# A change to a kernel

A Trainium2 kernel in raw Bass. Each change is traced through the code before it is run; then its result is given, and at the end why.

## The inputs

From the reference program:

~~~python
kernel_name = 'mk_vit_tower_d1_tok_img768_r4_a7be16'
~~~

The reference program's inputs, by name, type and shape:

~~~text
x: float32 [64, 3, 224, 224]
L0_tok_ln1_g: float32 [768]
L0_tok_ln1_b: float32 [768]
L0_tok_W: float32 [768, 192]
L0_tok_b: float32 [192]
L0_tok_ln2_g: float32 [192]
L0_tok_ln2_b: float32 [192]
L0_attn_w_qkv: float32 [576, 192]
L0_attn_b_qkv: float32 [576]
L0_attn_w_proj: float32 [192, 192]
L0_attn_b_proj: float32 [192]
L0_ffn_ln1_g: float32 [192]
L0_ffn_ln1_b: float32 [192]
L0_ffn_in_w: float32 [576, 192]
L0_ffn_in_b: float32 [576]
L0_ffn_out_w: float32 [192, 192]
L0_ffn_out_b: float32 [192]
L0_ffn_mlp_w1: float32 [192, 768]
L0_ffn_mlp_b1: float32 [768]
L0_ffn_mlp_w2: float32 [768, 192]
L0_ffn_mlp_b2: float32 [192]
L0_ffn_ln2_g: float32 [192]
L0_ffn_ln2_b: float32 [192]
L0_ffn_gate_w: float32 [4, 192]
L0_ffn_gate_b: float32 [4]
L0_ffn_exp_w1: float32 [4, 192, 768]
L0_ffn_exp_b1: float32 [4, 768]
L0_ffn_exp_w2: float32 [4, 768, 192]
L0_ffn_exp_b2: float32 [4, 192]
~~~

## The kernel

This version passes the check below. Parts that the changes do not touch are left out, as marked.

~~~python
import itertools
from contextlib import ExitStack
import concourse.bass as bass
from concourse import mybir
ALU = mybir.AluOpType
ACT = mybir.ActivationFunctionType
AX = mybir.AxisListType
F32 = mybir.dt.float32
F16 = mybir.dt.float16
EPS = 1e-5
WSCALE = 16.0
RSQRT_OPS = 2
COUNT_NAMES = itertools.count()
def wait(eng, sem, value):
    if not isinstance(value, int) or value > 0:
        eng.wait_ge(sem, value)
# ... lines 17 to 23 left out
        for sem, value in counts:
# ... lines 25 to 29 left out
        for sem, value in known:
            wait(eng, sem, value)
def attention_phase(nc, block, layers, patch_args, heads=12):
    n_tok, dim = layers[0][0].shape
    name = "a"
    NL = len(layers)
# ... lines 36 to 39 left out
    NU = NL * UL
# ... lines 41 to 43 left out
    tail = dim - 128
# ... lines 45 to 60 left out
        return nc.dram_tensor(f"{name}_{label}", shape, dt, kind="Internal").ap()
    qk_scr = scratch("qk", (2, 2, 3, dim, unit_t), F16)
    inv_scr = scratch("recip", (SUMS, half_t), F32)
    with ExitStack() as ctx:
        def sb(label, shape, dt):
            return ctx.enter_context(nc.sbuf_tensor(f"{name}_{label}", shape, dt))
        def ps(label, shape, dt=F32):
            return ctx.enter_context(nc.psum_tensor(f"{name}_{label}", shape, dt))
        def sem(label):
            return ctx.enter_context(nc.semaphore(f"{name}_{label}"))
# ... lines 71 to 76 left out
        ident = sb("ident", [128, 128], F32)
        lo_mask = sb("lo_mask", [128, 1], F32)
# ... lines 79 to 84 left out
        wf = sb("wf", [128, 2, 3 * dim], F32)
        wh = [sb(f"wh{i}", [128, 2, 3 * dim], F16) for i in range(NL)]
        wl = [sb(f"wl{i}", [128, 2, 3 * dim], F16) for i in range(NL)]
# ... lines 88 to 96 left out
        gcol = sb("gcol", [128, 2], F32)
        bcol = sb("bcol", [128, 2], F32)
# ... lines 99 to 101 left out
        mv = sb("mv", [half_t, 4, 2], F32)
# ... lines 103 to 118 left out
        w_in = [sem(f"w_in{i}") for i in range(NL)]
# ... lines 120 to 131 left out
        xn_s = sem("xn_s")
# ... lines 133 to 173 left out
        USES = {
# ... lines 175 to 178 left out
        def last_reader(use, step):
            order = [u for u in USES if BANK[u] == BANK[use]]
            for back in range(1, 4 * len(order)):
                at = order.index(use) - back
                _, kind, s, per_unit, this = USES[order[at % len(order)]]
# ... lines 184 to 394 left out
        def gpsimd_program(pool, patches):
# ... lines 396 to 437 left out
            def scale_tokens(u, b, layer):
                at, var = scale_ops(u, layer), mv[:, :, 1]
                scale, shift = scales[b], shifts[b]
# ... lines 441 to 459 left out
            def norm_tokens(u, b, layer):
                at, n, scale, shift = scale_ops(u, layer), 1 + layer, scales[b], shifts[b]
# ... lines 462 to 495 left out
        def scalar_program(act, patches):
# ... lines 497 to 618 left out
            def high_rows(u, b, m, layer):
                for which in range(2):
                    wait(act, scr_s[which], 64 * (u - 1))
                wait(act, qk_s, QB * u + m + 1)
                act.activation(qkh[b][:, m, :], misc[BANK[f"QK{m}"]][:, 0:unit_t], ACT.Identity,
                               bias=bq16[layer][:, m:m + 1]).then_inc(qh_s, 1)
# ... lines 625 to 647 left out
        def vector_program(dve, patches):
# ... lines 649 to 820 left out
            def low_rows(u, b, m, layer):
                for which in range(2):
                    wait(dve, scr_s[which], 64 * (u - 1))
                wait(dve, qh_s, QB * u + m + 1)
                dve.scalar_tensor_tensor(out=qkl[b][:, m, :], in0=misc[BANK[f"QK{m}"]][:, 0:unit_t],
                                         scalar=bq16[layer][:, m:m + 1], in1=qkh[b][:, m, :],
                                         op0=ALU.add, op1=ALU.subtract).then_inc(ql_s, 1)
# ... lines 828 to 838 left out
        def tensor_program(pe, patches):
# ... lines 840 to 852 left out
            def bias_products():
                pe.wait_ge(w_f[1], W_READY[1])
                for m in range(QB):
                    cs = slice(m * 128, (m + 1) * 128)
# ... lines 857 to 999 left out
            def rows(bank, u, b, m, layer):
                wait(pe, xl_s, 2 * (u + 1))
                cs = slice(m * 128, (m + 1) * 128)
# ... lines 1003 to 1015 left out
            def turn_rows(bank, u, part):
                if part == 0:
                    wait(pe, xn_s, NORM * u + 4)
                else:
                    wait(pe, xn_s, NORM * (u + 1))
                for t in range(4):
                    at = bank[:, t * half_t:(t + 1) * half_t]
                    if part == 0:
                        ins = pe.transpose(at, xn[:, t, 0:128], ident[0:half_t, 0:half_t])
                    else:
                        ins = pe.transpose(at, xn[:, t, 128:256], ident[0:half_t, 0:half_t])
                ins.then_inc(xt_s, 1)
# ... lines 1028 to 1090 left out
        ins = pe.matmul(out, lhs, rhs, start=(i == 0), stop=(i == len(terms) - 1))
    return ins
def tokenize_phase(nc, outer, block, img, dst, ln1_g, ln1_b, w, bias, ln2_g, ln2_b, told,
# ... lines 1094 to 1099 left out
    R = G_IMG * G_ROWS
# ... lines 1101 to 1104 left out
    feats, dim = w.shape
    KT = feats // 128
    line = patch * side
    UPG = cols // 2
    NU = n_groups * UPG
    half = feats // 2
    assert n_img % G_IMG == 0 and KT % 2 == 0
    with ExitStack() as ctx:
        def sb(label, shape, dt):
            return ctx.enter_context(nc.sbuf_tensor(f"t_{label}", shape, dt))
        def ps(label, shape, dt=F32):
            return ctx.enter_context(nc.psum_tensor(f"t_{label}", shape, dt))
        def sem(label):
            return outer.enter_context(nc.semaphore(f"t_{label}"))
        rows = [nc.alloc_sbuf_tensor_at("t_rows0", [R, chans, line], F32, offset=told["rows0"]), sb("rows1", [R, chans, line], F32)]
        ident = sb("ident", [128, 128], F32)
        ones = sb("ones", [128, R], F32)
        wraw = sb("wraw", [128, KT, dim], F32)
        wf = sb("wf", [128, KT, dim], F32)
        wh = sb("wh", [128, KT, dim], F16)
        wl = sb("wl", [128, KT, dim], F16)
        gcol = sb("gcol", [128, KT], F32)
        bcol = sb("bcol", [128, KT], F32)
        g16 = sb("g16", [128, KT], F32)
# ... lines 1129 to 1138 left out
        mv = [sb(f"mv{i}", [R, 4, 2], F32) for i in range(2)]
        rstd = [sb(f"rstd{i}", [R, 4], F32) for i in range(3)]
# ... lines 1141 to 1152 left out
        consts, w_in, col_in, row_in, w_ok, bp_s = sem("consts"), sem("w_in"), sem("col_in"), sem("row_in"), sem("w_ok"), sem("bp_s")
        rows_in = [sem(f"rows_in{i}") for i in range(2)]
        st_s, mv_s, norm_s = sem("st_s"), sem("mv_s"), sem("norm_s")
        xn_s, tr_s, xh_s, xl_s = sem("xn_s"), sem("tr_s"), sem("xh_s"), sem("xl_s")
# ... lines 1157 to 1207 left out
        def _(pool):
# ... lines 1209 to 1224 left out
            def step(s, kinds):
# ... lines 1226 to 1231 left out
                if "A" in kinds or "C" in kinds:
                    at = NORM * (s - FIRST)
                    cs = slice(0 if "A" in kinds else 2, 4 if "C" in kinds else 2)
# ... lines 1235 to 1250 left out
        def _(act):
# ... lines 1252 to 1266 left out
            def step(s, kinds):
                if "B" in kinds:
# ... lines 1269 to 1271 left out
                    for t in range(2):
                        wait(act, norm_s, NORM * (u + 1))
                        wait(act, tr_s, 2 * (u - 1) + t + 1)
                        act.activation(xn[t][:].rearrange("r (a x) -> r a x", x=patch), patches(rows[gb], 2 * v + t), ACT.Identity,
                                       scale=rstd[u % 3][:, t:t + 1], bias=shift[u % 3][:, t:t + 1]).then_inc(xn_s, 1)
# ... lines 1277 to 1282 left out
            def normalise(u, b):
                wait(act, norm_s, NORM * (u - FIRST + 1))
                wait(act, out_s[u % YN], 16 * (u // YN))
                for t in range(2):
                    act.activation(yn[u % YN][:, t, :], yp[b][0:R, t * dim:(t + 1) * dim], ACT.Identity,
                                   scale=rstd[u % 3][:, 2 + t:3 + t], bias=shift[u % 3][:, 2 + t:3 + t]).then_inc(yn_s, 1)
# ... lines 1289 to 1344 left out
        def _(pe):
# ... lines 1346 to 1352 left out
            def step(s, kinds):
                if "B" in kinds:
                    u = s + 1
                    for t in range(2):
                        wait(pe, xn_s, 2 * u + t + 1)
# ... lines 1358 to 1362 left out
                if "C" in kinds:
                    u, b = s, s % 2
                    for t in range(2):
# ... lines 1366 to 1368 left out
                        ins = products(pe, yp[b][0:R, t * dim:(t + 1) * dim],
                                       [(x[b][t][:, k, :], m[:, k, :]) for k in range(KT) for x, m in ((xh, wh), (xh, wl), (xl, wh))]
# ... lines 1371 to 1373 left out
def ffn_phase(nc, x3, h1, out, mlp, experts, ln_g, ln_b, gate_w, gate_b):
    n_tok, dim = x3.shape
    hid = mlp[0].shape[1]
    n_exp = experts[0].shape[0]
    NF = n_exp + 1
    P = 128
    T = 2 * P
    NU = n_tok // T
    CH = hid // P
    tail = dim - P
    MLP = n_exp
    LAYERS = [n_exp, 0, 1, 2, 3]
# ... lines 1386 to 1392 stand in the diff
    first_unit = [sum(sizes[:b]) for b in range(len(sizes))]
    NB = len(sizes)
    assert sum(sizes) == NU and n_exp == 4 and n_tok % T == 0 and CH == 6
    assert all(u % RING + n <= RING for u, n in zip(first_unit, sizes))
# ... lines 1397 to 1399 left out
    w1s = [experts[0][e] for e in range(n_exp)] + [mlp[0]]
    w2s = [experts[2][e] for e in range(n_exp)] + [mlp[2]]
# ... lines 1402 to 1408 stand in the diff
        def sem(label):
            return ctx.enter_context(nc.semaphore(f"f_{label}"))
        ident = sb("ident", [P, P], F32)
        lo_mask = sb("lo_mask", [P, 1], F32)
        row_mask = sb("row_mask", [P, 1], F32)
        ones = sb("ones", [P, P], F16)
        before = sb("before", [P, P], F16)
        w1f = [sb(f"w1f{i}", [P, 2, hid], F32) for i in range(2)]
        w2f = [sb(f"w2f{i}", [P, CH, dim], F32) for i in range(2)]
        w1h = sb("w1h", [P, NF, 2, hid], F16)
        w1l = sb("w1l", [P, NF, 2, hid], F16)
        w2h = sb("w2h", [P, NF, CH, dim], F16)
        w2l = sb("w2l", [P, NF, CH, dim], F16)
        b1c = sb("b1c", [P, NF, CH], F32)
        b2f = sb("b2f", [P, NF, dim], F32)
        b2h = sb("b2h", [P, NF, dim], F16)
        b2r = sb("b2r", [P, NF, dim], F16)
# ... lines 1426 to 1430 left out
        gcol = sb("gcol", [P, 2], F32)
        bcol = sb("bcol", [P, 2], F32)
# ... lines 1433 to 1439 stand in the diff
        place = sb("place", [P, T], F32)
        id_col = sb("id_col", [P, 4], F16)
        tile_no = sb("tile_no", [P, NT], F32)
# ... lines 1443 to 1447 left out
        x4 = [sb(f"x4_{i}", [P, 2, dim], F32) for i in range(3)]
        acc = [sb(f"acc{i}", [P, 2, dim], F32) for i in range(3)]
        stats = sb("stats", [P, 2, 6], F32)
# ... lines 1451 to 1457 stand in the diff
        hl = [sb(f"hl{i}", [P, CH, T], F16) for i in range(2)]
# ... lines 1459 to 1471 left out
        free_no = sb("free_no", [P, 4, n_exp], F32)
# ... lines 1473 to 1479 stand in the diff
        pad_at = sb("pad_at", [P, n_exp], I32)
# ... lines 1481 to 1485 left out
        past = sb("past", [P, n_exp, NT], F32)
        expert_f = sb("expert_f", [P, NT], F32)
# ... lines 1488 to 1503 stand in the diff
        small_in = sem("small_in")
        b1_in = sem("b1_in")
        w_sc = sem("w_sc")
        w_hi = sem("w_hi")
        w_lo = sem("w_lo")
# ... lines 1509 to 1525 left out
        xn_s = sem("xn_s")
        tm_s = sem("tm_s")
# ... lines 1528 to 1535 left out
        sc_s = [sem(f"sc_s{i}") for i in range(4)]
# ... lines 1537 to 1540 left out
        freed_s = sem("freed_s")
        mine_s = sem("mine_s")
# ... lines 1543 to 1552 stand in the diff
        ehl_s = sem("ehl_s")
        e2_s = sem("e2_s")
# ... lines 1555 to 1557 left out
        XN, PRE, POST = 3, 11, 6
# ... lines 1559 to 1564 left out
        W_DMAS = 4
        n_small = 2 * NF - 1 + 2 + 2 * 3
        N_CONST = 27
        def prep_step(n):
            return 3 * n
        @block.sync
        def _(sp):
            def load_weights(n):
# ... lines 1573 to 1578 stand in the diff
                sp.dma_start(w2f[n % 2][:], w2s[f].rearrange("(c p) e -> p c e", p=P)).then_inc(w_in[n % 2], 16)
            def load_unit(u):
# ... lines 1581 to 1588 left out
            for f in [MLP, *range(n_exp)]:
                sp.dma_start(b1c[:, f, :], b1s[f].rearrange("(c p) -> p c", p=P), allow_slow_non_contiguous=True).then_inc(b1_in if f == MLP else small_in, 16)
            load_unit(1)
            sp.wait_ge(consts, 4)
            for f in range(NF):
                sp.dma_start(b2f[0:2, f, :], b2s[f].partition_broadcast(2)).then_inc(small_in, 16)
            sp.dma_start(graw[:], gate_w).then_inc(small_in, 16)
            sp.dma_start(gb[:], gate_b.partition_broadcast(P)).then_inc(small_in, 16)
            for col, vec in ((gcol, ln_g), (bcol, ln_b)):
                v = vec.rearrange("(p o) -> p o", o=1)
                sp.dma_start(col[:, 0:1], v[0:P]).then_inc(small_in, 16)
                for part in range(2):
                    sp.dma_start(col[part * tail:(part + 1) * tail, 1:2], v[P:dim]).then_inc(small_in, 16)
            load_weights(1)
# ... lines 1603 to 1609 stand in the diff
                sp.dma_start(o_rows[:, 2 * u:2 * u + 2, :], acc[u % 3][:]).then_inc(out_s, 16)
            for s in range(NU + 2):
                if s + 2 < NU:
                    load_unit(s + 2)
                for n in range(2, NF):
                    if s == prep_step(n) - 2:
                        load_weights(n)
                if s >= 2:
                    store(s - 2)
# ... lines 1619 to 1625 stand in the diff
                sp.wait_ge(sc_s[j], 16 * NU)
# ... lines 1627 to 1635 stand in the diff
        def _(pool):
            pool.memset(ident[:], 0.0).then_inc(consts, 1)
            pool.memset(lo_mask[:], -1.0).then_inc(consts, 1)
            pool.wait_ge(consts, 2)
            pool.affine_select(out=ident[:], in_=ident[:], compare_op=ALU.not_equal, fill=1.0, base=0,
                               pattern=[[-1, P]], channel_multiplier=1).then_inc(consts, 1)
            pool.memset(lo_mask[0:64, :], 0.0).then_inc(first_s, 1)
# ... lines 1643 to 1652 left out
            pool.memset(zrows[:], 0.0).then_inc(consts, 1)
            pool.memset(zero16[:], 0.0).then_inc(consts, 1)
            pool.memset(xr[:], 0.0).then_inc(consts, 1)
            pool.memset(padrows[:], 0.0).then_inc(consts, 1)
# ... lines 1657 to 1666 left out
            pool.iota(zrows[:, :, ID], pattern=[[P, 2]], base=0, channel_multiplier=1, allow_small_or_imprecise_dtypes=True).then_inc(consts, 1)
            pool.iota(choice[:], pattern=[[1, 2], [0, n_exp]], base=0, channel_multiplier=0, allow_small_or_imprecise_dtypes=True).then_inc(consts, 1)
            pool.iota(region[:], pattern=[[CAP, n_exp]], base=0, channel_multiplier=0, allow_small_or_imprecise_dtypes=True).then_inc(consts, 1)
            pool.iota(expert_no[:], pattern=[[1, n_exp]], base=0, channel_multiplier=0, allow_small_or_imprecise_dtypes=True).then_inc(consts, 1)
            pool.iota(place[:], pattern=[[1, T]], base=0, channel_multiplier=0, allow_small_or_imprecise_dtypes=True).then_inc(consts, 1)
            pool.iota(tile_no[:], pattern=[[1, NT]], base=0, channel_multiplier=0, allow_small_or_imprecise_dtypes=True).then_inc(consts, 1)
            pool.iota(unit_ends[:], pattern=[[T, NU]], base=0, channel_multiplier=0, allow_small_or_imprecise_dtypes=True).then_inc(consts, 1)
            def scatter(u, tiles):
                b = batch_of[u]
                wait(pool, idx_s, b + 1)
                for t in tiles:
                    for c in range(2):
# ... lines 1679 to 1685 stand in the diff
                if due:
                    scatter(done, (0,))
                if 2 <= s < NU + 2:
                    u = s - 2
                    wait(pool, mv_s, 2 * (u + 1))
                    wait(pool, xn_s, XN * u)
                    rsqrt(pool, rsqrt_s, u * RSQRT_OPS, mv[:, :, 1], rstd[:], eps[:], minus_half[:])
# ... lines 1693 to 1702 left out
            for i in range(NT):
# ... lines 1704 to 1707 left out
                for t in range(2):
                    pool.indirect_dma_start(out, bass.IndirectOffsetOnAxis(ap=idg[i % 3][:, t:t + 1], axis=0), yo[i % 3][:, t, :], None,
                                            compute_op=ALU.add).then_inc(add_s[t], 16)
        @block.scalar
        def _(act):
# ... lines 1713 to 1725 stand in the diff
                wait(act, p1_s, 3 * (u - 1))
                act.copy(mh[u % 2][:].rearrange("p a t -> p (a t)"), tx[:, 0:2 * T]).then_inc(mh_s, 1)
            def hidden(u, pair):
# ... lines 1729 to 1732 left out
                    wait(act, p2_s, 2 * (u - 1))
                for c in (2 * pair, 2 * pair + 1):
# ... lines 1735 to 1740 stand in the diff
                for part in range(2):
                    act.activation(xf[:, part, :], tm[:, part * T:(part + 1) * T], ACT.Identity,
                                   scale=gcol[:, part:part + 1], bias=bcol[:, part:part + 1]).then_inc(xf_s, 1)
# ... lines 1744 to 1746 left out
            for s in range(NU + 6):
                if 1 <= s <= NU:
                    hidden(s - 1, 2)
                for n in range(1, NF):
                    if s == prep_step(n):
                        high_parts(n)
# ... lines 1753 to 1758 stand in the diff
                if s < NU:
                    hidden(s, 1)
                if s == 0:
                    small_parts()
                if s - 5 in batch_end:
                    b = batch_end[s - 5]
# ... lines 1765 to 1776 stand in the diff
                wait(act, ehl_s, q - 2)
                for c in (2 * pair, 2 * pair + 1):
# ... lines 1779 to 1793 stand in the diff
            def small_parts():
                dve.memset(sel[:], 0.0).then_inc(w_sc, 1)
# ... lines 1796 to 1799 left out
                dve.scalar_tensor_tensor(out=b2r[:], in0=b2h[:], scalar=row_mask[:, 0:1], in1=b2f[:],
                                         op0=ALU.mult, op1=ALU.add).then_inc(g_f, 1)
# ... lines 1802 to 1811 stand in the diff
                dve.tensor_tensor(ml[u % 2][:, 0, :], tx[:, 0:T], mh[u % 2][:, 0, :], ALU.subtract).then_inc(ml_s, 1)
                dve.scalar_tensor_tensor(out=ml[u % 2][:, 1, :], in0=mh[u % 2][:, 1, :], scalar=lo_mask[:, 0:1], in1=tx[:, T:2 * T],
                                         op0=ALU.mult, op1=ALU.add).then_inc(ml_s, 1)
            def low_hidden(u, pair):
                if pair == 0:
                    wait(dve, p2_s, 2 * (u - 1))
                wait(dve, hh_s, CH * u + 2 * (pair + 1))
                wait(dve, hf_s, CH * u + 2 * (pair + 1))
                dve.tensor_tensor(hl[u % 2][:, 2 * pair:2 * pair + 2, :], hf[pair][:], hh[u % 2][:, 2 * pair:2 * pair + 2, :],
                                  ALU.subtract).then_inc(hl_s, 1)
            def residual(u):
                wait(dve, p2_s, 2 * (u + 1))
                wait(dve, xn_s, XN * (u - 2))
                wait(dve, x_in[u % 4], 48 * (u // 4 + 1))
                dve.scalar_tensor_tensor(out=x4[u % 3][:], in0=p2[u % 2][:, 0:2 * dim].rearrange("p (t d) -> p t d", t=2),
                                         scalar=1.0 / WSCALE, in1=xin[u % 4][:, :, 0:dim],
                                         op0=ALU.mult, op1=ALU.add).then_inc(x4_s, 1)
                dve.wait_ge(x4_s, u + 1)
                for t in range(2):
                    dve.bn_stats(stats[:, t, :], x4[u % 3][:, t, :]).then_inc(st_s, 1)
                wait(dve, rsqrt_s, RSQRT_OPS * u)
                wait(dve, out_s, 16 * (u - 2))
                dve.tensor_tensor(acc[u % 3][:], x4[u % 3][:], hres[u % 4][:], ALU.add).then_inc(acc_s, 1)
                dve.wait_ge(st_s, 2 * (u + 1))
                dve.memset(spacer[:], 0.0)
# ... lines 1837 to 1855 stand in the diff
                m, at = 2 * sizes[b], PRE * b
                four = [P, m, n_exp, n_exp]
# ... lines 1858 to 1864 left out
                dve.tensor_tensor(ge[:, 0:m], ge[:, 0:m], below[:].unsqueeze(1).to_broadcast(four), ALU.mult).then_inc(route, 1)
                dve.tensor_tensor(gt[:, 0:m], gt[:, 0:m], above[:].unsqueeze(1).to_broadcast(four), ALU.mult).then_inc(route, 1)
# ... lines 1867 to 1877 left out
                dve.scalar_tensor_tensor(out=clg[:, 0:m], in0=rank[:, 0:m], scalar=2.0, in1=lg[:, 0:m], op0=ALU.is_lt, op1=ALU.mult).then_inc(route, 1)
# ... lines 1879 to 1881 left out
                dve.scalar_tensor_tensor(out=dlg[:, 0:m], in0=csum[:, 0:m].to_broadcast([P, m, n_exp]), scalar=-0.5, in1=lg[:, 0:m],
                                         op0=ALU.mult, op1=ALU.add).then_inc(route, 1)
# ... lines 1884 to 1913 left out
            def free_marks(k):
                e, t = k // 4, k % 4
                wait(dve, freed_s, k - 3)
                dve.tensor_scalar(free_oh[k % 4][:], place[:], free_no[:, t, e:e + 1], None, ALU.is_equal).then_inc(mark_s, 1)
# ... lines 1918 to 1923 left out
            for s in range(NU + 7):
# ... lines 1925 to 1930 left out
                for n in range(1, NF):
                    if s == prep_step(n):
# ... lines 1933 to 1939 left out
                if s < NU:
# ... lines 1941 to 1946 stand in the diff
                        free_numbers()
# ... lines 1948 to 1956 left out
            steps = [P, n_exp, NT]
            dve.wait_ge(idx_s, NB)
            dve.tensor_tensor(count[:], last, region[:], ALU.subtract).then_inc(tab_s, 1)
            dve.tensor_copy(pad_at[:], last).then_inc(tab_s, 1)
            dve.wait_ge(free_s, 4)
            dve.tensor_tensor(padid[:], free_id[:], ids[:, 0:2].unsqueeze(2).to_broadcast([P, 2, n_exp]), ALU.subtract).then_inc(tab_s, 1)
# ... lines 1963 to 1967 left out
            dve.tensor_tensor(padid[:], padid[:], few[:].unsqueeze(1).to_broadcast([P, 2, n_exp]), ALU.mult).then_inc(tab_s, 1)
# ... lines 1969 to 1974 left out
            dve.tensor_scalar(skip[:], tiles[:], -float(T), float(CAP), ALU.mult, ALU.add).then_inc(tab_s, 1)
# ... lines 1976 to 1982 left out
            dve.tensor_reduce(expert_f[:].unsqueeze(2), past[:, 0:SPARE].rearrange("p e i -> p i e"), AX.X, ALU.add).then_inc(tab_s, 1)
            dve.wait_ge(tab_s, 15)
            dve.tensor_tensor(past[:], past[:], skip[:].unsqueeze(2).to_broadcast(steps), ALU.mult).then_inc(tab_s, 1)
# ... lines 1986 to 1989 left out
            dve.scalar_tensor_tensor(out=row_f[:], in0=tile_no[:], scalar=float(T), in1=row_f[:], op0=ALU.mult, op1=ALU.add).then_inc(tab_s, 1)
# ... lines 1991 to 2004 stand in the diff
                    wait(dve, e2_s, 2 * (i - 1))
                wait(dve, ehf_s, CH * i + 2 * (pair + 1))
                dve.tensor_copy(hh[i % 2][:, cs, :], hf[pair][:]).then_inc(ehh_s, 1)
                dve.wait_ge(ehh_s, 3 * i + pair + 1)
                dve.tensor_tensor(hl[i % 2][:, cs, :], hf[pair][:], hh[i % 2][:, cs, :], ALU.subtract).then_inc(ehl_s, 1)
            def weigh(i):
                wait(dve, xg_s[i % 3], 16 * (i // 3 + 1))
# ... lines 2012 to 2019 stand in the diff
                wait(dve, e2_s, 2 * (i + 1))
                wait(dve, gate_s, i + 1)
# ... lines 2022 to 2028 stand in the diff
                if i >= 2:
                    weighted(i - 2)
                if 1 <= i <= NT:
# ... lines 2032 to 2039 stand in the diff
        def _(pe):
            pe.wait_ge(consts, 3)
            def small_parts():
                pe.wait_ge(consts, N_CONST)
                pe.wait_ge(small_in, 16 * n_small)
                pe.transpose(pg[:, 0:n_exp], graw[:, 0:P], ident[0:n_exp, 0:n_exp])
                pe.transpose(pg[0:tail, n_exp:2 * n_exp], graw[:, P:dim], ident[0:n_exp, 0:n_exp]).then_inc(g_t, 1)
            def turn_tokens(u):
                wait(pe, x_in[u % 4], 48 * (u // 4 + 1))
                wait(pe, ml_s, 2 * u)
                for part in range(2):
                    for t in range(2):
                        ins = pe.transpose(tx[:, part * T + t * P:part * T + (t + 1) * P], xin[u % 4][:, t, part * P:(part + 1) * P], ident[:])
                ins.then_inc(tx_s, 1)
            def first_product(u, c):
# ... lines 2055 to 2059 left out
                cs, h, l = slice(c * P, (c + 1) * P), mh[u % 2], ml[u % 2]
                ins = products(pe, p1[q % 2][:, (c % 2) * T:(c % 2) * T + T],
                               [(w1h[:, MLP, 0, cs], h[:, 0, :]), (w1l[:, MLP, 0, cs], h[:, 0, :]), (w1h[:, MLP, 0, cs], l[:, 0, :]),
                                (w1h[:, MLP, 1, cs], l[:, 1, :]), (w1l[:, MLP, 1, cs], l[:, 1, :])])
                if c % 2 == 1:
                    ins.then_inc(p1_s, 1)
            def second_product(u, c):
# ... lines 2067 to 2070 left out
                ts = slice(t * P, (t + 1) * P)
                o = p2[u % 2][:, t * dim:(t + 1) * dim]
                for j in (first, first + 1):
                    pe.matmul(o, hh[u % 2][:, j, ts], w2h[:, MLP, j, :], start=(j == 0), stop=False)
                    pe.matmul(o, hh[u % 2][:, j, ts], w2l[:, MLP, j, :], start=False, stop=False)
                    pe.matmul(o, hl[u % 2][:, j, ts], w2h[:, MLP, j, :], start=False, stop=False)
                if u == 0 and c == 2:
# ... lines 2078 to 2094 stand in the diff
                ins.then_inc(pg_s, 1)
            def prefix(b):
# ... lines 2097 to 2118 left out
            pe.wait_ge(w_lo, 2)
            for s in range(NU + 6):
                if s == 1:
                    small_parts()
                for c in range(CH):
# ... lines 2124 to 2132 left out
                        prefix(batch_end[s - 5])
                    if c == 3 and FREE < s <= FREE + 4:
# ... lines 2135 to 2159 stand in the diff
                t, first = c // 3, 2 * (c % 3)
                if c == 0:
                    wait(pe, y_s, 2 * (i - 1))
                wait(pe, ehl_s, 3 * i + c % 3 + 1)
                ts = slice(t * P, (t + 1) * P)
                o = p2[i % 2][:, t * dim:(t + 1) * dim]
                for j in (first, first + 1):
                    high = w2h[:, bass.ds(e, 1), j, :].rearrange("p a d -> p (a d)")
                    low = w2l[:, bass.ds(e, 1), j, :].rearrange("p a d -> p (a d)")
# ... lines 2169 to 2171 left out
                if c % 3 == 2:
                    bias = b2r[:, bass.ds(e, 1), :].rearrange("p a d -> p (a d)")
# ... lines 2174 to 2180 stand in the diff
                    e = pe.value_load(expert_i[0:1, i:i + 1], min_val=0, max_val=n_exp - 1)
                for c in range(CH):
                    if i < NT:
# ... lines 2184 to 2191 stand in the diff
    def scratch(label):
        return nc.dram_tensor(label, (n_tok, dim), F32, kind="Internal").ap()
# ... lines 2194 to 2222 left out
~~~

## The check

Each version is built for the chip and then run in the instruction-level simulator with its race detector on. The run must end, and the outputs must be finite and agree with the reference within bounds. A version can fail by a data race, a semaphore race, a deadlock, NaN or inf, wrong values, a read of memory that it has not written, or a refusal by the build. The simulator fills memory that was never written with NaN and refuses most reads of bytes that still belong to an earlier tile. The race detector takes semaphore waits and drains, with what follows from them, as order. Queue order serves between TensorE's matmuls and transposes, except in the row-tile case below; on another engine it does not order a compute instruction's write after an earlier compute instruction's read, whatever the distance. It also counts as data races, when nothing orders them, two engines on one PSUM bank and 32-partition quadrant, reads included; two matmuls from different row tiles of one tiling mode into one bank and quadrant; and two Pool instructions in which different Q7 cores both read or both write the same 16 partitions, the cores being counted from each operand's start partition. A wait on an engine's compute instruction covers its earlier compute instructions. Most reads of SBUF or PSUM bytes last written under another tensor's name are refused, padding included.

## Change 1, to the kernel above

~~~diff
--- before.py
+++ after.py
@@ -1386,7 +1386,10 @@
     CAP = n_tok + T
     SPARE = n_exp - 1
     NT = 2 * NU + SPARE
-    DUP, COMB, ID, RW = dim, dim + tail, dim + tail + n_exp, dim + tail + n_exp + 4
+    HIGH, LOW_TAIL, LOW, META = dim, dim + tail, dim + tail + P, 400
+    WORDS = META // 2
+    COMB, ID = LOW // 2, LOW // 2 + n_exp
+    assert dim - P == tail == 64 and LOW == 3 * P and ID < WORDS
     sizes = [5] * 8 + [2, 2, 2, 1, 1, 1]
     RING = 10
     BMAX = 2 * max(sizes)
@@ -1402,7 +1405,7 @@
     b1s = [b1_e[e] for e in range(n_exp)] + [mlp[1]]
     b2s = [b2_e[e] for e in range(n_exp)] + [mlp[3]]
     I32, U32 = mybir.dt.int32, mybir.dt.uint32
-    listed = nc.dram_tensor("f_listed", (n_exp * CAP + SPARE * T, RW), F32, kind="Internal").ap()
+    listed = nc.dram_tensor("f_listed", (n_exp * CAP + SPARE * T, META), F16, kind="Internal").ap()
     with ExitStack() as ctx:
         def sb(label, shape, dt):
             return ctx.enter_context(nc.sbuf_tensor(f"f_{label}", shape, dt))
@@ -1433,7 +1436,7 @@
         eps = sb("eps", [P, 2], F32)
         minus_half = sb("minus_half", [P, 2], F32)
         ids = sb("ids", [P, 2 * NU], F32)
-        zrows = sb("zrows", [P, 2, RW], F32)
+        zrows = sb("zrows", [P, 2, WORDS], F32)
         choice = sb("choice", [P, 2, n_exp], F32)
         region = sb("region", [P, n_exp], F32)
         expert_no = sb("expert_no", [P, n_exp], F32)
@@ -1451,7 +1454,10 @@
         mv = sb("mv", [P, 2, 2], F32)
         rstd = sb("rstd", [P, 2], F32)
         spacer = sb("spacer", [P, 1], F32)
-        xr = sb("xr", [P, 2 * RING, RW], F32)
+        xr = sb("xr", [P, 2 * RING, WORDS], F32)
+        xr16 = xr.bitcast(F16)
+        xnf = [sb(f"xnf{i}", [P, 2, 256], F32) for i in range(3)]
+        g16 = sb("g16", [P, 2], F32)
         xf = sb("xf", [P, 2, T], F32)
         hf = [sb(f"hf{i}", [P, 2, T], F32) for i in range(3)]
         hh = [sb(f"hh{i}", [P, CH, T], F16) for i in range(2)]
@@ -1473,7 +1479,7 @@
         free_oh = [sb(f"free_oh{i}", [P, T], F16) for i in range(4)]
         zero16 = sb("zero16", [P, 2 * n_exp], F16)
         free_id = sb("free_id", [P, 2, n_exp], F32)
-        padrows = sb("padrows", [P, n_exp, 2, RW], F32)
+        padrows = sb("padrows", [P, n_exp, 2, WORDS], F32)
         count = sb("count", [P, n_exp], F32)
         few = sb("few", [P, n_exp], F32)
         padid = sb("padid", [P, 2, n_exp], F32)
@@ -1488,16 +1494,14 @@
         expert_i = sb("expert_i", [P, NT], I32)
         row_f = sb("row_f", [P, NT], F32)
         row_i = sb("row_i", [P, NT], I32)
-        xg = [sb(f"xg{i}", [P, 2, RW], F32) for i in range(3)]
+        xg = [sb(f"xg{i}", [P, 2, WORDS - LOW // 2], F32) for i in range(3)]
+        xe = [sb(f"xe{i}", [P, 3, T], F16) for i in range(3)]
         mine = sb("mine", [P, 2, n_exp], F32)
         gate = [sb(f"gate{i}", [P, 2, 1], F32) for i in range(3)]
         idg = [sb(f"idg{i}", [P, 2], U32) for i in range(3)]
-        eh = [sb(f"eh{i}", [P, 2, T], F16) for i in range(2)]
-        el = [sb(f"el{i}", [P, 2, T], F16) for i in range(2)]
         yo = [sb(f"yo{i}", [P, 2, dim], F32) for i in range(3)]
         bank = [ctx.enter_context(nc.psum_tensor(f"f_bank{i}", [P, 512], F32)) for i in range(8)]
         p1, p2, tx, tm, pg, pos = bank[0:2], bank[2:4], bank[4], bank[5], bank[6], bank[7]
-        tg = bank[4:6]
         consts = sem("consts")
         first_s = sem("first_s")
         w_in = [sem(f"w_in{i}") for i in range(2)]
@@ -1543,10 +1547,11 @@
         pad_s = sem("pad_s")
         zero_s = sem("zero_s")
         xg_s = [sem(f"xg_s{i}") for i in range(3)]
-        tg_s = sem("tg_s")
-        ef_s = sem("ef_s")
-        eh_s = sem("eh_s")
-        el_s = sem("el_s")
+        xe_s = [sem(f"xe_s{i}") for i in range(3)]
+        split_s = sem("split_s")
+        g16_s = sem("g16_s")
+        fold_s = sem("fold_s")
+        bias_s = sem("bias_s")
         e1_s = sem("e1_s")
         ehf_s = sem("ehf_s")
         ehh_s = sem("ehh_s")
@@ -1573,6 +1578,7 @@
                 f = LAYERS[n]
                 if n >= 2:
                     sp.wait_ge(w_lo, 2 * (n - 1))
+                    wait(sp, fold_s, n - 2)
                 sp.dma_start(w1f[n % 2][:, 0, :], w1s[f][0:P]).then_inc(w_in[n % 2], 16)
                 for part in range(2):
                     sp.dma_start(w1f[n % 2][part * tail:(part + 1) * tail, 1, :], w1s[f][P:dim]).then_inc(w_in[n % 2], 16)
@@ -1603,7 +1609,7 @@
             sp.wait_ge(consts, N_CONST)
             for k in range(SPARE):
                 at = n_exp * CAP + k * T
-                sp.dma_start(listed[at:at + T, :].rearrange("(t p) d -> p t d", p=P), zrows[:]).then_inc(zero_s, 16)
+                sp.dma_start(listed[at:at + T, :].rearrange("(t p) d -> p t d", p=P), zrows.bitcast(F16)[:]).then_inc(zero_s, 16)
             def store(u):
                 wait(sp, acc_s, u + 1)
                 wait(sp, out_s, 16 * u)
@@ -1619,7 +1625,7 @@
             sp.wait_ge(tab_s, PADS_READY)
             for e in range(n_exp):
                 at = sp.value_load(pad_at[0:1, e:e + 1], min_val=0, max_val=n_exp * CAP - T)
-                sp.dma_start(listed[bass.ds(at, T), :].rearrange("(t p) d -> p t d", p=P), padrows[:, e]).then_inc(pad_s, 16)
+                sp.dma_start(listed[bass.ds(at, T), :].rearrange("(t p) d -> p t d", p=P), padrows.bitcast(F16)[:, e]).then_inc(pad_s, 16)
             sp.wait_ge(pad_s, 16 * n_exp)
             sp.wait_ge(zero_s, 16 * SPARE)
             for j in range(4):
@@ -1627,9 +1633,10 @@
             sp.wait_ge(tab_s, TABLES)
             for i in range(NT):
                 at = sp.value_load(row_i[0:1, i:i + 1], min_val=0, max_val=n_exp * CAP + (SPARE - 1) * T)
-                wait(sp, tg_s, i - 2)
+                wait(sp, e1_s, 3 * (i - 2))
+                sp.dma_start_transpose(xe[i % 3][:], listed[bass.ds(at, T), 0:LOW]).then_inc(xe_s[i % 3], 16)
                 wait(sp, gate_s, i - 2)
-                sp.dma_start(xg[i % 3][:], listed[bass.ds(at, T), :].rearrange("(t p) d -> p t d", p=P)).then_inc(xg_s[i % 3], 16)
+                sp.dma_start(xg[i % 3].bitcast(F16)[:], listed[bass.ds(at, T), LOW:META].rearrange("(t p) d -> p t d", p=P)).then_inc(xg_s[i % 3], 16)
             sp.wait_ge(add_s[0], 16 * NT)
             sp.wait_ge(add_s[1], 16 * NT)
         @block.gpsimd
@@ -1679,7 +1686,7 @@
                         j = 2 * t + c
                         wait(pool, sc_s[j], 16 * u)
                         pool.indirect_dma_start(listed, bass.IndirectOffsetOnAxis(ap=idx[b % 4][:, 2 * (u - first_unit[b]) + t, c:c + 1], axis=0),
-                                                xr[:, 2 * (u % RING) + t, :], None).then_inc(sc_s[j], 16)
+                                                xr16[:, 2 * (u % RING) + t, :], None).then_inc(sc_s[j], 16)
             done = 0
             for s in range(NU + 6):
                 due = done < NU and first_unit[batch_of[done]] + sizes[batch_of[done]] - 1 <= s - 6
@@ -1713,13 +1720,19 @@
             def small_parts():
                 act.wait_ge(small_in, 16 * n_small)
                 act.mul(b2f[:], b2f[:], WSCALE).then_inc(w_sc, 1)
+                act.mul(g16[:], gcol[:], WSCALE).then_inc(g16_s, 1)
                 act.wait_ge(g_t, 1)
                 act.copy(gf[:, 0, :], pg[:, 0:n_exp]).then_inc(g_f, 1)
                 act.copy(gf[0:tail, 1, :], pg[0:tail, n_exp:2 * n_exp]).then_inc(g_f, 1)
             def high_parts(n):
                 f = LAYERS[n]
                 act.wait_ge(w_in[n % 2], 16 * W_DMAS * (n // 2 + 1))
-                act.mul(w1h[:, f], w1f[n % 2][:], WSCALE).then_inc(w_hi, 1)
+                if n == 0:
+                    act.mul(w1h[:, f], w1f[n % 2][:], WSCALE).then_inc(w_hi, 1)
+                else:
+                    act.wait_ge(g16_s, 1)
+                    act.mul(w1h[:, f, 0], w1f[n % 2][:, 0, :], g16[:, 0:1])
+                    act.mul(w1h[:, f, 1], w1f[n % 2][:, 1, :], g16[:, 1:2]).then_inc(w_hi, 1)
                 act.mul(w2h[:, f], w2f[n % 2][:], WSCALE).then_inc(w_hi, 1)
             def high_tokens(u):
                 wait(act, tx_s, u + 1)
@@ -1735,6 +1748,12 @@
                     src = p1[q % 2][:, (c % 2) * T:(c % 2) * T + T]
                     act.activation(hh[u % 2][:, c, :], src, ACT.Gelu, bias=b1c[:, MLP, c:c + 1], scale=1.0 / WSCALE).then_inc(hh_s, 1)
                     act.activation(hf[pair][:, c % 2, :], src, ACT.Gelu, bias=b1c[:, MLP, c:c + 1], scale=1.0 / WSCALE).then_inc(hf_s, 1)
+            def high_rows(u):
+                at = 2 * (u % RING)
+                wait(act, xn_s, XN * u + 2)
+                for j in range(4):
+                    wait(act, sc_s[j], 16 * (u - RING + 1))
+                act.copy(xr16[:, at:at + 2, 0:dim], xnf[u % 3][:, :, 0:dim]).then_inc(split_s, 1)
             def affine_tokens(u):
                 wait(act, tm_s, u + 1)
                 wait(act, pg_s, u)
@@ -1753,6 +1772,7 @@
                 if s < NU:
                     hidden(s, 0)
                 if 3 <= s < NU + 3:
+                    high_rows(s - 3)
                     affine_tokens(s - 3)
                 if s + 1 < NU:
                     high_tokens(s + 1)
@@ -1765,12 +1785,6 @@
                     m = 2 * sizes[b]
                     wait(act, route, PRE * (b + 1))
                     act.activation(th[:, 0:m], dlg[:, 0:m], ACT.Tanh).then_inc(th_s, 1)
-            def affine_rows(i):
-                wait(act, tg_s, i + 1)
-                wait(act, el_s, 2 * i)
-                for part in range(2):
-                    act.activation(xf[:, part, :], tg[i % 2][:, part * T:(part + 1) * T], ACT.Identity,
-                                   scale=gcol[:, part:part + 1], bias=bcol[:, part:part + 1]).then_inc(ef_s, 1)
             def expert_hidden(i, pair, e):
                 q = 3 * i + pair
                 wait(act, e1_s, q + 1)
@@ -1779,15 +1793,13 @@
                     act.activation(hf[pair][:, c % 2, :], p1[q % 2][:, (c % 2) * T:(c % 2) * T + T], ACT.Gelu,
                                    bias=b1c[:, bass.ds(e, 1), c], scale=1.0 / WSCALE).then_inc(ehf_s, 1)
             act.wait_ge(tab_s, TABLES)
-            affine_rows(0)
+            act.wait_ge(bias_s, n_exp)
             for i in range(NT + 1):
                 if i >= 1:
                     expert_hidden(i - 1, 2, e)
                 if i < NT:
                     e = act.value_load(expert_i[0:1, i:i + 1], min_val=0, max_val=n_exp - 1)
                     expert_hidden(i, 0, e)
-                    if i + 1 < NT:
-                        affine_rows(i + 1)
                     expert_hidden(i, 1, e)
         @block.vector
         def _(dve):
@@ -1802,10 +1814,24 @@
                 dve.tensor_copy(id_col[:], ids[:, 0:4]).then_inc(g_f, 1)
             def low_parts(n):
                 f = LAYERS[n]
-                for j, (wf, wh, wl) in enumerate(((w1f[n % 2], w1h, w1l), (w2f[n % 2], w2h, w2l))):
-                    dve.wait_ge(w_hi, 2 * n + j + 1)
-                    dve.scalar_tensor_tensor(out=wl[:, f], in0=wf[:], scalar=WSCALE, in1=wh[:, f],
+                dve.wait_ge(w_hi, 2 * n + 1)
+                if n == 0:
+                    dve.scalar_tensor_tensor(out=w1l[:, f], in0=w1f[0][:], scalar=WSCALE, in1=w1h[:, f],
                                              op0=ALU.mult, op1=ALU.subtract).then_inc(w_lo, 1)
+                else:
+                    dve.wait_ge(g16_s, 1)
+                    for part in range(2):
+                        ins = dve.scalar_tensor_tensor(out=w1l[:, f, part], in0=w1f[n % 2][:, part, :], scalar=g16[:, part:part + 1],
+                                                       in1=w1h[:, f, part], op0=ALU.mult, op1=ALU.subtract)
+                    ins.then_inc(w_lo, 1)
+                dve.wait_ge(w_hi, 2 * n + 2)
+                dve.scalar_tensor_tensor(out=w2l[:, f], in0=w2f[n % 2][:], scalar=WSCALE, in1=w2h[:, f],
+                                         op0=ALU.mult, op1=ALU.subtract).then_inc(w_lo, 1)
+            def folded_bias(n):
+                f = LAYERS[n]
+                dve.wait_ge(small_in, 16 * n_small)
+                dve.wait_ge(fold_s, n)
+                dve.tensor_tensor(b1c[:, f, :], b1c[:, f, :], pg[:, 16 + CH * f:16 + CH * f + CH], ALU.add).then_inc(bias_s, 1)
             def low_tokens(u):
                 wait(dve, mh_s, u + 1)
                 wait(dve, p1_s, 3 * (u - 1))
@@ -1837,19 +1863,28 @@
                 for t in range(2):
                     dve.bn_aggr(mv[:, t, :], stats[:, t, :]).then_inc(mv_s, 1)
             def normed(u):
-                at = 2 * (u % RING)
                 wait(dve, rsqrt_s, RSQRT_OPS * (u + 1))
-                for j in range(4):
-                    wait(dve, sc_s[j], 16 * (u - RING + 1))
+                wait(dve, tm_s, u - 2)
+                wait(dve, split_s, 3 * (u - 2))
                 for t in range(2):
-                    dve.tensor_scalar(xr[:, at + t, 0:dim], x4[u % 3][:, t, :], mv[:, t, 0:1], rstd[:, t:t + 1],
+                    dve.tensor_scalar(xnf[u % 3][:, t, 0:dim], x4[u % 3][:, t, :], mv[:, t, 0:1], rstd[:, t:t + 1],
                                       ALU.subtract, ALU.mult).then_inc(xn_s, 1)
                 dve.wait_ge(xn_s, XN * u + 2)
-                dve.tensor_copy(xr[:, at:at + 2, DUP:DUP + tail], xr[:, at:at + 2, P:dim]).then_inc(xn_s, 1)
+                dve.tensor_copy(xnf[u % 3][:, :, dim:256], xnf[u % 3][:, :, P:dim]).then_inc(xn_s, 1)
+            def low_rows(u):
+                at = 2 * (u % RING)
+                wait(dve, split_s, 3 * u + 1)
+                dve.tensor_tensor(xr16[:, at:at + 2, HIGH:LOW_TAIL], xnf[u % 3][:, :, P:dim], xr16[:, at:at + 2, P:dim],
+                                  ALU.subtract).then_inc(split_s, 1)
+                dve.tensor_tensor(xr16[:, at:at + 2, LOW_TAIL:LOW], xnf[u % 3][:, :, 0:P], xr16[:, at:at + 2, 0:P],
+                                  ALU.subtract).then_inc(split_s, 1)
             def logits(u):
                 at = 2 * (u - first_unit[batch_of[u]])
                 wait(dve, pg_s, u + 1)
                 wait(dve, route, PRE * batch_of[u])
+                for n in range(1, NF):
+                    if u == prep_step(n) - 3:
+                        folded_bias(n)
                 dve.tensor_tensor(lg[:, at:at + 2, :], pg[:, 0:2 * n_exp].rearrange("p (t e) -> p t e", t=2),
                                   gb[:].unsqueeze(1).to_broadcast([P, 2, n_exp]), ALU.add).then_inc(lg_s, 1)
             def choose(b):
@@ -1941,6 +1976,8 @@
                     low_hidden(s, 1)
                 if s == 0:
                     small_parts()
+                if 3 <= s < NU + 3:
+                    low_rows(s - 3)
                 if s - 5 in batch_end:
                     place_rows(batch_end[s - 5])
                     if s == FREE:
@@ -1991,14 +2028,6 @@
             dve.wait_ge(tab_s, 19)
             dve.tensor_copy(row_i[:], row_f[:]).then_inc(tab_s, 1)
             dve.wait_ge(tab_s, TABLES)
-            def split_rows(i):
-                wait(dve, ef_s, 2 * (i + 1))
-                wait(dve, e1_s, 3 * (i - 1))
-                dve.tensor_copy(eh[i % 2][:], xf[:]).then_inc(eh_s, 1)
-                dve.wait_ge(eh_s, i + 1)
-                dve.tensor_tensor(el[i % 2][:, 0, :], xf[:, 0, :], eh[i % 2][:, 0, :], ALU.subtract).then_inc(el_s, 1)
-                dve.scalar_tensor_tensor(out=el[i % 2][:, 1, :], in0=eh[i % 2][:, 1, :], scalar=lo_mask[:, 0:1], in1=xf[:, 1, :],
-                                         op0=ALU.mult, op1=ALU.add).then_inc(el_s, 1)
             def split_hidden(i, pair):
                 cs = slice(2 * pair, 2 * pair + 2)
                 if pair == 0:
@@ -2012,8 +2041,8 @@
                 for t in range(2):
                     wait(dve, add_s[t], 16 * (i - 2))
                 dve.scalar_tensor_tensor(out=mine[:], in0=expert_no[:].unsqueeze(1).to_broadcast([P, 2, n_exp]), scalar=expert_f[:, i:i + 1],
-                                         in1=xg[i % 3][:, :, COMB:ID], op0=ALU.is_equal, op1=ALU.mult).then_inc(mine_s, 1)
-                dve.tensor_copy(idg[i % 3][:], xg[i % 3][:, :, ID]).then_inc(mine_s, 1)
+                                         in1=xg[i % 3][:, :, 0:n_exp], op0=ALU.is_equal, op1=ALU.mult).then_inc(mine_s, 1)
+                dve.tensor_copy(idg[i % 3][:], xg[i % 3][:, :, n_exp]).then_inc(mine_s, 1)
                 dve.wait_ge(mine_s, 2 * (i + 1))
                 dve.tensor_reduce(gate[i % 3][:], mine[:], AX.X, ALU.add).then_inc(gate_s, 1)
             def weighted(i):
@@ -2022,7 +2051,6 @@
                 for t in range(2):
                     dve.tensor_scalar(yo[i % 3][:, t, :], p2[i % 2][:, t * dim:(t + 1) * dim], gate[i % 3][:, t, 0:1], None,
                                       ALU.mult).then_inc(y_s, 1)
-            split_rows(0)
             for i in range(NT + 2):
                 if i < NT:
                     weigh(i)
@@ -2032,8 +2060,6 @@
                     split_hidden(i - 1, 2)
                 if i < NT:
                     split_hidden(i, 0)
-                if i + 1 < NT:
-                    split_rows(i + 1)
                 if i < NT:
                     split_hidden(i, 1)
         @block.tensor
@@ -2078,17 +2104,28 @@
                     pe.wait_ge(g_f, 4)
                 if c % 3 == 2:
                     pe.matmul(o, ones[:], b2r[:, MLP, :], start=False, stop=True).then_inc(p2_s, 1)
+            def fold(n):
+                f, at = LAYERS[n], 16 + CH * LAYERS[n]
+                pe.wait_ge(w_in[n % 2], 16 * W_DMAS * (n // 2 + 1))
+                pe.wait_ge(small_in, 16 * n_small)
+                for c in range(CH):
+                    cs = slice(c * P, (c + 1) * P)
+                    pe.matmul(pg[:, at + c:at + c + 1], w1f[n % 2][:, 0, cs], bcol[:, 0:1], start=True, stop=False)
+                    ins = pe.matmul(pg[:, at + c:at + c + 1], w1f[n % 2][0:tail, 1, cs], bcol[0:tail, 1:2], start=False, stop=True)
+                ins.then_inc(fold_s, 1)
             def turn_normed(u):
-                at = 2 * (u % RING)
                 wait(pe, xn_s, XN * (u + 1))
                 wait(pe, xf_s, 2 * u)
                 for part in range(2):
                     for t in range(2):
-                        ins = pe.transpose(tm[:, part * T + t * P:part * T + (t + 1) * P], xr[:, at + t, part * P:(part + 1) * P], ident[:])
+                        ins = pe.transpose(tm[:, part * T + t * P:part * T + (t + 1) * P], xnf[u % 3][:, t, part * P:(part + 1) * P], ident[:])
                 ins.then_inc(tm_s, 1)
             def gate_logits(u):
                 wait(pe, xf_s, 2 * (u + 1))
                 wait(pe, lg_s, u)
+                for n in range(1, NF):
+                    if u == prep_step(n) - 3:
+                        fold(n)
                 for t in range(2):
                     ins = products(pe, pg[:, t * n_exp:(t + 1) * n_exp],
                                    [(xf[:, part, t * P:(t + 1) * P], gf[:, part, :]) for part in range(2)])
@@ -2135,25 +2172,18 @@
                         free_products(s - FREE - 1)
                     if c == 5 and 3 <= s < NU + 3:
                         gate_logits(s - 3)
-            def turn_rows(i):
-                wait(pe, xg_s[i % 3], 16 * (i // 3 + 1))
-                wait(pe, ef_s, 2 * (i - 1))
-                for part in range(2):
-                    for t in range(2):
-                        ins = pe.transpose(tg[i % 2][:, part * T + t * P:part * T + (t + 1) * P], xg[i % 3][:, t, part * P:(part + 1) * P], ident[:])
-                ins.then_inc(tg_s, 1)
             def expert_first(i, c, e):
                 q = 3 * i + c // 2
                 if c == 0:
-                    wait(pe, el_s, 2 * (i + 1))
+                    wait(pe, xe_s[i % 3], 16 * (i // 3 + 1))
                 if c % 2 == 0:
                     wait(pe, ehf_s, 2 * q - 2)
-                cs, h, l = slice(c * P, (c + 1) * P), eh[i % 2], el[i % 2]
+                cs, x = slice(c * P, (c + 1) * P), xe[i % 3]
                 def weights(w, part):
                     return w[:, bass.ds(e, 1), part, cs].rearrange("p a c -> p (a c)")
                 ins = products(pe, p1[q % 2][:, (c % 2) * T:(c % 2) * T + T],
-                               [(weights(w1h, 0), h[:, 0, :]), (weights(w1l, 0), h[:, 0, :]), (weights(w1h, 0), l[:, 0, :]),
-                                (weights(w1h, 1), l[:, 1, :]), (weights(w1l, 1), l[:, 1, :])])
+                               [(weights(w1h, 0), x[:, 0, :]), (weights(w1l, 0), x[:, 0, :]), (weights(w1h, 0), x[:, 2, :]),
+                                (weights(w1h, 1), x[:, 1, :]), (weights(w1l, 1), x[:, 1, :])])
                 if c % 2 == 1:
                     ins.then_inc(e1_s, 1)
             def expert_second(i, c, e):
@@ -2174,7 +2204,6 @@
                     pe.matmul(o, ones[:], bias, start=False, stop=True).then_inc(e2_s, 1)
             pe.wait_ge(w_lo, 2 * NF)
             pe.wait_ge(tab_s, TABLES)
-            turn_rows(0)
             e = last = None
             for i in range(NT + 1):
                 if i < NT:
@@ -2184,8 +2213,6 @@
                         expert_first(i, c, e)
                     if i >= 1:
                         expert_second(i - 1, c, last)
-                    if c == 2 and i + 1 < NT:
-                        turn_rows(i + 1)
                 last = e
 def vit_tower(nc, a, out):
     n_tok, dim = out.shape[0] * out.shape[1], out.shape[2]
~~~

### Trace

1. Hunks in order.
- Row layout: RW gives way to fp16 rows of META=400 (HIGH=192, LOW_TAIL=256, LOW=384) with WORDS=200, COMB=192, ID=196. `listed`, `zrows`, `xr` and `padrows` are resized.
- New buffers: `xr16` view, `xnf[3]`, `g16`, `xe[3]`. `xg` shrinks to 8 words. `eh`, `el`, `tg` go.
- Semaphores: `xe_s`, `split_s`, `g16_s`, `fold_s`, `bias_s` replace `tg_s`, `ef_s`, `eh_s`, `el_s`.
- SP: extra `fold_s` wait in `load_weights`; bitcast stores; a transposing load into `xe`.
- Pool: scatter from `xr16`.
- ACT: `g16`, scaled `high_parts`, `high_rows`; `affine_rows` removed.
- DVE: scaled `low_parts`, `folded_bias`, `normed` into `xnf`, `low_rows`; `split_rows` removed.
- PE: `fold` into `pg` columns 16 to 39; `turn_normed` from `xnf`; `turn_rows` removed; `expert_first` reads `xe`.

2. Does the layout hold? Fp16 columns 0:192 hold the high parts, 192:256 the low part of the tail, 256:384 the low part of the first 128. Column 384 is word 192, so COMB is words 192..195, ID 196, and 197..199 keep the zeros of `pool.memset(xr[:], 0.0)`. `xg` gets columns 384:400, 8 words; combination at 0:4, identity at 4. Disjoint and fully written.

3. Does `xe` give the same product? Part 0 is high first, part 1 is high tail on partitions 0..63 and low tail on 64..127, part 2 is low first. The weights' part 1 duplicates the tail in both halves (`part * tail:(part + 1) * tail`). The removed `el[:, 1]` had this same mixture, and the five terms match. Algebra closes.

4. Is the affine step preserved? Weights become 16·g·w, split high and low. Bias needs w transposed times beta. `fold` contracts 128 rows with `bcol[:, 0:1]` and 64 rows with `bcol[0:tail, 1:2]`, so the duplicate half is not counted twice. `w1f` is unscaled and `b1c` is added after `scale=1.0 / WSCALE`, so units agree. Zero pad rows now yield only the folded bias, equal to the old affine of zero, and their combination is zero.

5. `fold` in PSUM: LAYERS[1..4] are 0..3, columns 16..39 of bank 6, inside 512. Each column is a closed start/stop pair. The PSUM page of the Trainium skill says a first matmul clears the bits of the whole bank but not its data; no group in the printed `pg` code is open across it. The logits columns 0:8 are written afterwards. Whether `prefix` touches `pg` is left out.

6. Bank conflicts on `pg`: PE at u=0, 3, 6, 9 folds after `wait(pe, lg_s, u)`. DVE reads after `pg_s, u + 1` and `fold_s, n`. PE's next write waits for `lg_s, u + 1`, which is raised by the instruction behind `folded_bias` on DVE and so covers it. ACT's early `pg` reads precede `pe.wait_ge(g_f, 4)`. Closed.

7. Weight buffers: `load_weights(3)` overwrites slot 1 after `w_lo` ≥ 4 and `fold_s` ≥ 1; n=4 needs `w_lo` 6 and `fold_s` 2. ACT's unsignalled first `mul` is covered by the second's `w_hi`, and DVE's part 0 by part 1's `w_lo`. Cycle? Load 3 is issued at SP step 7, needing fold(1) of PE step 3; fold(3) at step 9 needs load 3. Acyclic.

8. `act.mul(..., g16[:, 0:1])` takes a per-partition operand. The ScalarE page allows scale as a [128,1] pointer; `g16_s` orders its write, and `small_parts` at s=0 precedes `high_parts(1)` at s=3.

9. `xnf[u % 3]`: normed(3) waits `tm_s` ≥ 1 and `split_s` ≥ 3, which is unit 0's transposes and both halves of its split. `turn_normed` waits all three `xn_s` increments, and `high_rows` the two it reads. Reuse is covered if `split_s` means what it says.

10. Can `split_s` be met by other increments? ACT adds one, DVE two per unit. `low_rows(u)` needs 3u+1; DVE can have given at most 2u, so high_rows(u) is in. For normed(u) at 3(u-2), high_rows(u-2) must not stand in for low_rows(u-3). high_rows(u-2) waits on normed(u-2). If normed(u-2) sits behind low_rows(u-3) in DVE's queue, the wait covers it. The call of `normed` is in lines left out; placement at the start of step u+3 for unit u, or at the end of step u+2, is behind `low_rows(s - 3)`. A call of `normed(s - 2)` ahead of it within the step would not be covered by this argument. It stays a small residue.

11. `xr` reuse: the `sc_s` waits moved from DVE to ACT's `high_rows`. DVE's `low_rows` follows `split_s`, so it inherits them; its place in the step precedes `place_rows` for s-5. Scatter waits `idx_s`, a DVE instruction behind low_rows of that batch. Pool's memset precedes `rsqrt_s`, hence `normed`, hence `high_rows`. Scatter(0) goes at Pool step 10 and high_rows(10) at ACT step 13, so no cycle appears.

12. Expert loop: `xe[i % 3]` is overwritten after `e1_s` ≥ 3(i-2), exactly expert_first(i-3); i=3 needs 3. PE waits `xe_s[i % 3]`, 16 per trip, one semaphore per slot. `xg` reuse waits `gate_s, i - 2`, behind both its DVE readers. `expert_first` q=0 and 1 have no `ehf_s` wait; `tab_s` TABLES covers DVE instructions that had waited for every `hf_s`, so ACT's earlier reads of p1 are past.

13. Removed waits: with `split_rows` gone, does `mine` stay safe between weigh(i-1)'s reduce and weigh(i)? `split_hidden(i - 1, 0)` waits `ehh_s` on a DVE copy behind that reduce, so it does. ACT reads `b1c` after `bias_s` ≥ 4. `xf` and `tg` have no later users.

14. Is the transposing DMA legal? The DMA page asks for two-byte dtype, an SBUF destination, the SP or ACT queue, partitions a multiple of 16: fp16, [256, 384] into [128, 3, 256], from SP. Only SP transposes, so the two-stream corruption warning does not arise; `listed` is complete after the `sc_s`, `pad_s` and `zero_s` waits. The Trainium skill does not say whether the builder accepts the three-dimensional destination with a register row offset.

15. Bitcast halves of fp32 words may look like fp16 NaN in `scatter` and the `xg` load, but both are plain same-dtype copies and the words are read as fp32. Space: `xnf` 6144, `xe` 4608 and `g16` 8 against about 17920 bytes freed, so it shrinks.

16. Weighing: no certain fault was met. The riskiest new access is the transposed read into `xe`, closed by `wait(pe, xe_s[i % 3], 16 * (i // 3 + 1))` and `wait(sp, e1_s, 3 * (i - 2))`. Remaining doubts are the builder's form of the transpose, `split_s` shared by two engines, and unseen `pg` users. The forecast is a pass.

Verdict before the run: it passes the check (chance of passing: 68 in 100).

### Result

The version produced NaN or inf.

~~~text
NonfiniteError: f_xr has 9 nan elements, 0.017578125%
~~~

## Trying a fix

Step 15 met these halves and dismissed them. 9 NaN elements at 0.017578125% make 51200 read, which is 128 x 400: one operand `xr16[:, 2 * (u % RING) + t, :]` of `scatter`. Its columns from LOW on are halves of fp32 words, the combination weights and the identity. The low half of a weight is arbitrary mantissa, and its five fp16 exponent bits are all ones about once in 32. The change to fp16 for `listed` and for the scatter source set this off. The pad stores and the `xg` load have the same slip; an identity such as 8223 has low half 0x7C00, an fp16 infinity. The repair tried here moves the rows as fp32 words. Finite fp16 pairs always make finite fp32 words, so only the transposing load of columns 0:LOW needs the fp16 view.

~~~diff
--- before.py
+++ after.py
@@ -1406,5 +1406,7 @@
     b2s = [b2_e[e] for e in range(n_exp)] + [mlp[3]]
     I32, U32 = mybir.dt.int32, mybir.dt.uint32
-    listed = nc.dram_tensor("f_listed", (n_exp * CAP + SPARE * T, META), F16, kind="Internal").ap()
+    listed_rows = nc.dram_tensor("f_listed", (n_exp * CAP + SPARE * T, WORDS), F32, kind="Internal")
+    listed = listed_rows.ap()
+    listed16 = listed_rows.bitcast(F16)
     with ExitStack() as ctx:
         def sb(label, shape, dt):
@@ -1610,5 +1612,5 @@
             for k in range(SPARE):
                 at = n_exp * CAP + k * T
-                sp.dma_start(listed[at:at + T, :].rearrange("(t p) d -> p t d", p=P), zrows.bitcast(F16)[:]).then_inc(zero_s, 16)
+                sp.dma_start(listed[at:at + T, :].rearrange("(t p) d -> p t d", p=P), zrows[:]).then_inc(zero_s, 16)
             def store(u):
                 wait(sp, acc_s, u + 1)
@@ -1626,5 +1628,5 @@
             for e in range(n_exp):
                 at = sp.value_load(pad_at[0:1, e:e + 1], min_val=0, max_val=n_exp * CAP - T)
-                sp.dma_start(listed[bass.ds(at, T), :].rearrange("(t p) d -> p t d", p=P), padrows.bitcast(F16)[:, e]).then_inc(pad_s, 16)
+                sp.dma_start(listed[bass.ds(at, T), :].rearrange("(t p) d -> p t d", p=P), padrows[:, e]).then_inc(pad_s, 16)
             sp.wait_ge(pad_s, 16 * n_exp)
             sp.wait_ge(zero_s, 16 * SPARE)
@@ -1635,7 +1637,7 @@
                 at = sp.value_load(row_i[0:1, i:i + 1], min_val=0, max_val=n_exp * CAP + (SPARE - 1) * T)
                 wait(sp, e1_s, 3 * (i - 2))
-                sp.dma_start_transpose(xe[i % 3][:], listed[bass.ds(at, T), 0:LOW]).then_inc(xe_s[i % 3], 16)
+                sp.dma_start_transpose(xe[i % 3][:], listed16[bass.ds(at, T), 0:LOW]).then_inc(xe_s[i % 3], 16)
                 wait(sp, gate_s, i - 2)
-                sp.dma_start(xg[i % 3].bitcast(F16)[:], listed[bass.ds(at, T), LOW:META].rearrange("(t p) d -> p t d", p=P)).then_inc(xg_s[i % 3], 16)
+                sp.dma_start(xg[i % 3][:], listed[bass.ds(at, T), LOW // 2:WORDS].rearrange("(t p) d -> p t d", p=P)).then_inc(xg_s[i % 3], 16)
             sp.wait_ge(add_s[0], 16 * NT)
             sp.wait_ge(add_s[1], 16 * NT)
@@ -1687,5 +1689,5 @@
                         wait(pool, sc_s[j], 16 * u)
                         pool.indirect_dma_start(listed, bass.IndirectOffsetOnAxis(ap=idx[b % 4][:, 2 * (u - first_unit[b]) + t, c:c + 1], axis=0),
-                                                xr16[:, 2 * (u % RING) + t, :], None).then_inc(sc_s[j], 16)
+                                                xr[:, 2 * (u % RING) + t, :], None).then_inc(sc_s[j], 16)
             done = 0
             for s in range(NU + 6):
~~~

Every plain copy now reads fp32 words: real weights and identities, or pairs of finite fp16 values, which cannot have eight ones in the fp32 exponent. The transposing load sees only columns 0:384, true fp16 numbers. Row bytes, buffer sizes and semaphore counts stay as they were. The new risk is `bitcast` on a DRAM tensor, printed so far only for SBUF; behind it the transposing load and the folded bias have not yet been proved by a run. Chance of passing: 66 in 100.

The patched version passed the check.

The run confirms that the check passes once no DMA reads fp32 halves through an fp16 operand, and that `bitcast` works on the DRAM tensor. The patched version was not run on a chip. The patch only quiets the check: the same bytes move in the same order, and nothing of the change is given up. No run tested the `xg`, pad and zero hunks alone. Whether the pad rows carry such identities rests on left-out lines.

## Why change 1 failed

The rule that decides the case follows from the message and the patched run: in this simulator the operand of a copy must be finite in the dtype of the view through which it is read, even where no arithmetic reads it. The earlier kernel kept to it because `listed` and `xr` were `F32` throughout, so each weight and identity was moved as the number that it is.

The DMA page of the Trainium skill describes the default op as a memcpy and a cast as needing unequal dtypes, so on a chip the copies would move these bytes unchanged.

The trace in hindsight. Step 15 went wrong. It named the fault, "Bitcast halves of fp32 words may look like fp16 NaN", and closed it with "both are plain same-dtype copies". That is an argument about bytes on the chip. It assumed without support that the check looks only at results of arithmetic, while the check as printed lists "NaN or inf" as a failure of its own, with no such limit. Step 16 then left the matter out of its doubts.

The printed lines showed the exposure, though not that a copy's operand is tested: `COMB, ID = LOW // 2, LOW // 2 + n_exp` puts fp32 weights inside the row, and `xr16[:, 2 * (u % RING) + t, :]` hands the whole row to a DMA as fp16. With the low halves of 128 rows in each scatter, a hit was nearly certain.

The recounted figures hold: 17,920 bytes freed, 6,144 for `xnf`, 4,608 for `xe`, and fold columns 16 to 39. The trace's doubt about the builder's form of the transpose did not come true: the patched version builds and passes with it.

To carry over. When a change packs fp32 words into rows read as fp16, check every copy that carries those words through an fp16 view: this simulator judges finiteness by the dtype of the view that is read, even where a memcpy would leave the bytes intact.
